# A change to a kernel

A Trainium2 kernel in raw Bass. Each change is traced through the code before it is run; then its result is given, and at the end why.

## The inputs

From the reference program:

~~~python
kernel_name = 'mk_seq_postln_d1_jaxref_r4_b59cee'
_drawn_inputs = setup_inputs
def setup_inputs(seed: int=0):
    np.random.seed(seed)
    _w = jnp.asarray
    def _L0_attn_setup():
        import jax, jax.numpy as jnp
        import numpy as np
        IN_FEATURES = 512
        HEAD_NUM = 64
        D = IN_FEATURES // HEAD_NUM
        SCALE = float(np.sqrt(D))
        key = jax.random.key(seed)
        ks = jax.random.split(key, 9)
        F = IN_FEATURES
        x = jax.random.normal(ks[0], (4, 256, F), dtype=jnp.float32)
        w = lambda k: jax.random.normal(k, (F, F), dtype=jnp.float32) * 0.02
        b = lambda k: jax.random.normal(k, (F,), dtype=jnp.float32) * 0.01
        return {'x': x, 'Wq': w(ks[1]), 'bq': b(ks[2]), 'Wk': w(ks[3]), 'bk': b(ks[4]), 'Wv': w(ks[5]), 'bv': b(ks[6]), 'Wo': w(ks[7]), 'bo': b(ks[8])}
    _L0_attn_in = _L0_attn_setup()
    def _L0_ffn_setup():
        import jax, jax.numpy as jnp
        import numpy as np
        TOPK = 6
        CAP = 256
        ROUTE_SCALE = 1.0
        key = jax.random.key(seed)
        k = jax.random.split(key, 6)
        B, T, C = (2, 512, 512)
        E, H, HS = (64, 64, 128)
        std = 0.01
        return {'x': jax.random.normal(k[0], (B, T, C), jnp.float32), 'w_gate': jax.random.normal(k[1], (C, E), jnp.float32) * std, 'w_shared_up': jax.random.normal(k[2], (C, 2 * HS), jnp.float32) * std, 'w_shared_down': jax.random.normal(k[3], (HS, C), jnp.float32) * std, 'w_up': jax.random.normal(k[4], (E, C, 2 * H), jnp.float32) * std, 'w_down': jax.random.normal(k[5], (E, H, C), jnp.float32) * std}
    _L0_ffn_in = _L0_ffn_setup()
    _d = {'L0_attn_x': _L0_attn_in['x'], 'L0_attn_Wq': _L0_attn_in['Wq'], 'L0_attn_bq': _L0_attn_in['bq'], 'L0_attn_Wk': _L0_attn_in['Wk'], 'L0_attn_bk': _L0_attn_in['bk'], 'L0_attn_Wv': _L0_attn_in['Wv'], 'L0_attn_bv': _L0_attn_in['bv'], 'L0_attn_Wo': _L0_attn_in['Wo'], 'L0_attn_bo': _L0_attn_in['bo'], 'L0_ffn_w_gate': _L0_ffn_in['w_gate'], 'L0_ffn_w_shared_up': _L0_ffn_in['w_shared_up'], 'L0_ffn_w_shared_down': _L0_ffn_in['w_shared_down'], 'L0_ffn_w_up': _L0_ffn_in['w_up'], 'L0_ffn_w_down': _L0_ffn_in['w_down']}
    _x0 = _d['L0_attn_x']
    _d['L0_attn_x'] = jax.random.normal(jax.random.fold_in(jax.random.key(seed), 1), (1, 2048, 512), dtype=_x0.dtype)
    del _x0
    return _d
def setup_inputs(seed=0):
    import zlib
    import numpy as np
    out = dict(_drawn_inputs(seed))
    spreads = {}
    factors = {'L0_attn_Wq': 8.0,
     'L0_attn_bq': 8.0,
     'L0_attn_Wk': 8.0,
     'L0_attn_bk': 8.0,
     'L0_attn_Wv': 7.693,
     'L0_attn_bv': 8.0,
     'L0_attn_Wo': 6.288,
     'L0_attn_bo': 5.907,
     'L0_ffn_w_gate': 8.0,
     'L0_ffn_w_shared_up': 8.0,
     'L0_ffn_w_shared_down': 8.0,
     'L0_ffn_w_up': 8.0,
     'L0_ffn_w_down': 8.0}
    for name, (base, spread) in spreads.items():
        noise = np.random.default_rng([zlib.crc32(name.encode()), seed]).standard_normal(out[name].shape)
        drawn = base * np.exp(spread * noise) if base else spread * noise
        out[name] = jnp.asarray(drawn.astype(out[name].dtype))
    for name, factor in factors.items():
        out[name] = (out[name] * factor).astype(out[name].dtype)
    return out
~~~

## The kernel

This version passes the check below. Parts that the changes do not touch are left out, as marked.

~~~python
from contextlib import ExitStack
import numpy as np
import concourse.bass as bass
from concourse import mybir
F32 = mybir.dt.float32
F32R = mybir.dt.float32r
BF16 = mybir.dt.bfloat16
U32 = mybir.dt.uint32
ALU = mybir.AluOpType
ACT = mybir.ActivationFunctionType
AX = mybir.AxisListType
P = 128
BANK = 512
def ticks():
    now = [0]
    def to(n):
        while now[0] < n:
            now[0] += 1
            yield
# ... lines 20 to 24 left out
def build(nc, x, x_t, Wq, bq, Wk, bk, Wv, bv, Wo, bo, w_gate, w_sup, w_sdown, w_up, w_down, out):
    _, T, C = x.shape
    D = 64
    H = C // D
    SCALE = float(np.sqrt(8.0))
    E = w_gate.shape[2]
# ... lines 31 to 35 left out
    QC = 256
    QT = QC // P
    NCH = T // QC
# ... lines 39 to 45 left out
    with ctx:
        def sb(name, shape, dt=F32, stack=ctx):
            return stack.enter_context(nc.sbuf_tensor(name, shape, dt))
        def sem(name):
            return ctx.enter_context(nc.semaphore(name))
        def hbm(name, shape, dt=F32):
            return nc.dram_tensor(name, shape, dt).ap()
# ... lines 53 to 58 left out
        pv_acc = ctx.enter_context(nc.psum_tensor("pv_acc", [P, BANK], F32))
        misc = ctx.enter_context(nc.psum_tensor("misc", [P, BANK], F32))
        ident = sb("ident", [P, P])
# ... lines 62 to 79 left out
        q_hi.append(sb("q_hi1", [P, 2 * BANK], F32R, early))
        q_lo.append(sb("q_lo1", [P, 2 * BANK], F32R, early))
# ... lines 82 to 87 left out
        before = sb("before", [P, P], BF16, att)
# ... lines 89 to 91 left out
        row_min = sb("row_min", [P, 2, QT, 2], F32, att)
        row_sum = sb("row_sum", [P, 2, QT, 2], F32, att)
        row_total = sb("row_total", [P, QT], F32, att)
# ... lines 95 to 107 left out
        prob = sb("prob", [P, 2, QT, T], F32, att)
        p_hi = [sb(f"p_hi{i}", [P, 4, QC], F32R, att) for i in range(2)]
        p_lo = [sb(f"p_lo{i}", [P, 4, QC], F32R, att) for i in range(2)]
        q_stack = [sb(f"q_stack{i}", [P, 2, QC], F32R, att) for i in range(2)]
        scaled = sb("scaled", [P, QC], F32, att)
        moved = sb("moved", [P, QC], F32, att)
        feats = sb("feats", [P, H // 2, QC], F32, att)
        resid = [sb(f"resid{i}", [P, WITH], F32, att) for i in range(QT)]
# ... lines 116 to 136 left out
        row_inv = sb("row_inv", [P, QT, 2 * D], F32, att)
# ... lines 138 to 147 left out
        rows_behind = [sb(f"rows_behind_{part}", [P, KC, CAP], F32R, behind) for part in ("hi", "lo")]
# ... lines 149 to 152 left out
        up_pairs.append(sb(f"up_pair{NB // 2 - 1}", [P, 2, KC, 2 * HE]))
# ... lines 154 to 166 left out
        NP, ND = 13 + DEFER, 6
        rows_hi.append(sb("rows_hi2", [P, KC, CAP], F32R, moe))
        rows_lo.append(sb("rows_lo2", [P, KC, CAP], F32R, moe))
        up_pairs += [sb(f"up_pair{i}", [P, 2, KC, 2 * HE], F32, moe) for i in range(NB // 2, 11)]
        down_w += [sb(f"down_w{i}", [2 * HE, C], F32, moe) for i in range(NB // 2, ND)]
        up_pairs += [sb(f"up_pair{i}", [P, 2, KC, 2 * HE], F32, moe) for i in range(11, 13)]
        moe.close()
        rows_hi.append(rows_behind[0])
        rows_lo.append(rows_behind[1])
        LATE_ROWS = (0, 1, 3)
        NG, BY_PE = 7, 3
        got = [sb(f"got{i}", [P, TOPK, C]) for i in range(NG)]
        f_stats = hid[0][:, 0:12].rearrange("p (t n) -> p t n", t=2)
        f_mv = hid[0][:, 12:12 + 2 * NT].rearrange("p (t n) -> p t n", n=2)
        f_rstd, f_shift = (hid[0][:, 44 + i * NT:44 + (i + 1) * NT] for i in range(2))
        g_const, g_lo, g_vlo, g_join, g_bias, g_root, g_count = (sem(f"pool_{n}") for n in (
            "const", "p_lo", "v_lo", "join", "bias", "root", "count"))
        g_wlo, g_froot, v_uplo = sem("pool_up_lo"), sem("pool_final_root"), sem("dve_up_lo")
        p_k, p_q, p_v = (sem(f"pe_{n}") for n in ("k", "q", "v"))
        p_scores, p_turned, p_pv, p_spread = (sem(f"pe_{n}") for n in ("scores", "turned", "pv", "spread"))
# ... lines 187 to 193 stand in the diff
            "x_lo", "w_lo", "k_lo", "q_lo", "v_add", "v_lo"))
        v_min, v_lo, v_sum, v_inv, v_scaled, v_feats = (sem(f"dve_{n}") for n in (
            "min", "p_lo", "sum", "inverse", "evacuated", "feats"))
        v_resid, v_norm = sem("dve_resid"), sem("dve_norm")
        v_meas, v_route = [sem(f"dve_measure{j}") for j in range(2)], [sem(f"dve_route{j}") for j in range(2)]
        v_suplo, v_rlo, v_gate, v_hid, v_base = (sem(f"dve_{n}") for n in (
            "sup_lo", "rows_lo", "gate", "hid", "base"))
        v_acc, v_fin, a_out = sem("dve_acc"), sem("dve_final"), sem("act_out")
        a_diag, p_comb, v_rowat, v_code = sem("act_diag"), sem("pe_combined"), sem("dve_row_at"), sem("dve_code")
        d_x = [sem(f"dma_x{i}") for i in range(KC + 3)]
        d_w = [sem(f"dma_w{i}") for i in range(KC + 2)]
        d_bias, d_bv, d_once, d_wo, d_zero, d_sup = (sem(f"dma_{n}") for n in (
            "bias", "bv", "once", "wo", "zero", "sup"))
        d_qst, d_q = [sem(f"dma_q_store{i}") for i in range(2)], [sem(f"dma_q{i}") for i in range(2)]
        d_moved, d_feats, d_st, d_st_late = (sem(f"dma_{n}") for n in ("moved", "feats", "x1_store", "x1_store_late"))
        d_scat = [sem(f"dma_scatter{j}") for j in range(2)]
        d_resid = [sem(f"dma_resid{j}") for j in range(QT)]
        SH = NT // 2 - DEFER
        NI = SH + E
        for d in range(DEFER):
            unused = base[:, 2 * (SH - 1 + d):2 * (SH + d), :].rearrange("p t n -> p (t n)")
            up_pairs.append(unused.rearrange("p (g k h) -> p g k h", g=2, k=KC))
        d_r, d_up = [sem(f"dma_rows{b}") for b in range(NB)], [sem(f"dma_up{b}") for b in range(NP)]
        d_down = [sem(f"dma_down{b}") for b in range(ND)]
        d_yzero, d_fill = sem("dma_y_zero"), sem("dma_zero_block")
        d_y = [sem(f"dma_y{b}") for b in range(NY)]
        d_got = [sem(f"dma_got{i}") for i in range(NG)]
        d_last = [sem(f"dma_got_last{i}") for i in range(3)]
        d_o, v_last = sem("dma_out"), sem("dve_last")
        STEPS, LAG = 4, 6
        LAST = NCH * H * STEPS
# ... lines 225 to 239 left out
        for s in range(LAST + LAG):
            takes += ([("turn", s - LAG)] if s >= LAG else []) + ([("scores", s)] if s < LAST else [])
# ... lines 242 to 252 left out
        def wait_bank(e, take, bank):
# ... lines 254 to 266 left out
            elif kind == "turn" and n % 2:
                e.wait_ge(a_copy, n // 2 + 1)
# ... lines 269 to 315 left out
        AHEAD, K_ROUTE, END = NB - 1, 16, NCH - 1
        P0, P1 = 14, 38
# ... lines 318 to 329 left out
        def attention_over(e):
            e.wait_ge(p_scores, LAST)
            e.wait_ge(p_pv, LAST)
# ... lines 333 to 339 left out
        def head_used(e, h):
            e.wait_ge(p_scores, (END * H + h) * STEPS + STEPS)
# ... lines 342 to 347 left out
        def bank_of(c, j):
            return pv_acc if c == END and j else misc
        def after(n, part):
            return 3 * (n + LEAD) + part
# ... lines 352 to 371 left out
        def load_rows(e, n):
# ... lines 373 to 378 left out
            elif n >= SH:
                rows_free(e, b, n - SH)
                if n < SH + NB:
                    for j in range(2):
                        e.wait_ge(d_scat[j], 16 * TOPK * NCH)
# ... lines 384 to 390 left out
        def load_up(e, pair):
# ... lines 392 to 396 left out
            elif pair >= NB // 2:
                attention_over(e)
                if pair == 10:
                    head_out(e, NCH * H - 1)
                if 11 <= pair < 13:
                    e.wait_ge(p_proj, 2 * NCH)
# ... lines 403 to 406 left out
                if pair == 12:
                    for j in range(2):
                        e.wait_ge(v_route[j], K_ROUTE * NCH)
# ... lines 410 to 414 left out
        def load_down(e, pair):
            b = pair % ND
            if pair < ND:
                attention_over(e)
                if pair >= NB // 2:
                    head_out(e, NCH * H - 1)
# ... lines 421 to 423 left out
        LAST_TILE, BESIDE, PIECES = NT - 1, NT - 4, 3
        FINAL = [range(t, t + 2) for t in range(0, BESIDE, 2)] + [range(t, t + 1) for t in range(BESIDE, NT)]
        part_of = {u: n for n, part in enumerate(FINAL) for u in part}
# ... lines 427 to 441 left out
        def sync(e):
# ... lines 443 to 465 left out
            e.dma_start(zero_hbm.rearrange("p (u n) -> p u n", n=ZW), zeros[:, :].unsqueeze(1).to_broadcast(
# ... lines 467 to 469 left out
            for n in range(8):
                pair, g = divmod(n, 2)
                e.wait_ge(v_qlo, n + 1)
                for part, src in ((0, q_hi[g]), (1, q_lo[g])):
                    e.dma_start(q_hbm[pair, part, :, g * 2 * BANK:(g + 1) * 2 * BANK],
# ... lines 475 to 477 left out
            def load_q(m):
# ... lines 479 to 481 left out
                src = q_hbm[h // 2, :, (h % 2) * D:(h % 2 + 1) * D, c * QC:(c + 1) * QC].rearrange("s c q -> c s q")
                for half in (slice(0, D), slice(D, P)):
# ... lines 484 to 494 left out
            def chunk_end(c):
# ... lines 496 to 498 left out
                yield from to(P1)
                store_x1(2 * c + 1, 1)
                yield from to(P1 + 30)
            def load_resid(c, j):
# ... lines 503 to 507 left out
                e.dma_start(rows_of_chunk(c, j), x_tiles[c * QT + j]).then_inc(d_resid[j], 16)
            def load_for_shared(s):
# ... lines 510 to 512 left out
                elif s == 23:
                    for j in range(QT):
# ... lines 515 to 523 left out
            for s in range(LAST + LAG + 2):
                if s < LAST and s % STEPS == STEPS - 1 and s // STEPS + 2 < NCH * H:
                    load_q(s // STEPS + 2)
                side_step(jobs)
                mv, uv = divmod(s - LAG - 1, STEPS)
                if mv >= 0 and uv == STEPS - 1:
                    e.wait_ge(v_scaled, mv + 1)
                    e.dma_start(moved[0:D, :], scaled[D:P, :]).then_inc(d_moved, 16)
                    if mv % H == H - 1 and mv // H < END:
                        jobs.append(chunk_end(mv // H))
                mj, uj = divmod(s - LAG - 2, STEPS)
                if mj >= 0 and uj == STEPS - 1 and mj % 2:
                    e.wait_ge(g_join, mj + 1)
                    e.dma_start(feats[D:P, (mj % H) // 2, :], moved[0:D, :]).then_inc(d_feats, 16)
# ... lines 538 to 541 left out
                load_for_shared(s - END * H * STEPS)
                if s == STEPS:
                    e.wait_ge(v_vadd, NS)
                    e.dma_start(wo_sb[:, :, :], Wo[:, :, :]).then_inc(d_wo, 16)
                elif 2 * STEPS <= s < 2 * STEPS + E - Z_EARLY:
                    zero_disp(range(Z_EARLY + s - 2 * STEPS, Z_EARLY + s - 2 * STEPS + 1))
# ... lines 548 to 589 left out
        def gpsimd(e):
            e.memset(ident[:, :], 0.0).then_inc(g_const, 1)
            e.wait_ge(g_const, 1)
            e.affine_select(out=ident[:, :], in_=ident[:, :], compare_op=ALU.not_equal, fill=1.0, base=0,
# ... lines 594 to 605 left out
            for g in range(NS):
                e.wait_ge(a_vhi, 2 * g + 2)
                src = v_plain[g % 2][:, 0, :].rearrange("p (h c) -> p h c", h=H)
                e.tensor_tensor(v_pair[:, 2 * g, :, D:P], src, v_pair[:, 2 * g, :, 0:D].bitcast(F32),
# ... lines 610 to 624 left out
                    e.wait_ge(v_code, 2 * c + j + 1)
                e.indirect_dma_start(
                    disp_hbm, bass.IndirectOffsetOnAxis(scat[j][:, k:k + 1], 0), sent_of_chunk(c, j), None,
                    bounds_check=E * CAP - 1, oob_is_err=False).then_inc(d_scat[j], 16)
            def chunk_end(c):
                to = ticks()
                yield from to(10)
                root(c, 0)
                yield from to(P0 + 1)
                root(c, 1)
                yield from to(P0 + 15)
                count(c, 0)
                yield from to(P1)
                e.wait_ge(v_route[0], K_ROUTE * c + 12)
                if c == 0:
                    e.wait_ge(d_zero, 16 * E)
                scatter(c, 0, 0)
                scatter(c, 0, 1)
                yield from to(P1 + 2)
                scatter(c, 0, 2)
                scatter(c, 0, 3)
# ... lines 646 to 652 stand in the diff
                    if k == 0:
                        e.wait_ge(v_route[1], K_ROUTE * c + 12)
                    scatter(c, 1, k)
                    scatter(c, 1, k + 1)
            def last_end(c):
                to = ticks()
                yield from to(after(-1, 1))
                root(c, 0)
                root(c, 1)
                yield from to(after(0, 0))
                count(c, 0)
                for j in range(2):
                    yield from to(after(0, 1 + j))
                    e.wait_ge(v_route[j], K_ROUTE * c + 12)
                    for k in range(TOPK):
                        scatter(c, j, k)
            jobs = []
            for s in range(LAST + LAG + 2):
                r = s - LAG
                if 0 <= r < LAST and r % 2:
                    m, u = divmod(r, STEPS)
                    e.wait_ge(a_copy, r // 2 + 1)
                    e.tensor_tensor(p_lo[1][:, 2:4, :], prob[:, m % 2, :, (4 * u + 2) * P:(4 * u + 4) * P],
                                    p_hi[1][:, 2:4, :].bitcast(F32), ALU.subtract).then_inc(g_lo, 1)
                side_step(jobs)
                mv, uv = divmod(s - LAG - 1, STEPS)
                if mv >= 0 and uv == STEPS - 1 and mv % H == H - 1 and mv // H < END:
                    jobs.append(chunk_end(mv // H))
# ... lines 681 to 684 left out
                if s - END * H * STEPS in (31, 33):
                    bias_resid(END, (s - END * H * STEPS - 31) // 2)
                mj, uj = divmod(s - LAG - 2, STEPS)
                if mj >= 0 and uj == STEPS - 1:
# ... lines 689 to 691 left out
                    target = moved[0:D, :] if mj % 2 else feats[0:D, (mj % H) // 2, :]
                    e.tensor_tensor(target, scaled[0:D, :], moved[0:D, :], ALU.add).then_inc(g_join, 1)
# ... lines 694 to 720 left out
            for n, part in enumerate(FINAL):
                tiles = slice(part.start, part.stop)
                if LAST_TILE in part:
# ... lines 724 to 727 left out
                e.tensor_tensor(f_rstd[:, tiles], f_mv[:, tiles, 1], half_neg[:, :].to_broadcast([P, len(part)]),
# ... lines 729 to 731 left out
        def scalar(e):
            def split_weights(i):
# ... lines 734 to 737 left out
                e.activation(w_hi[m % 2][:, ks, :], w_raw[m][:, ks, :], ACT.Copy).then_inc(a_whi, 1)
            def split_x(i):
                g, ks = x_piece(i)
                e.wait_ge(d_x[i], 16)
                e.activation(x_hi[:, 4 * g:4 * g + 4, ks, :].rearrange("p t k q -> p k t q"),
                             x_raw[g][:, ks, :].rearrange("p k (t q) -> p k t q", t=4), ACT.Copy).then_inc(a_xhi, 1)
# ... lines 744 to 748 left out
            for n in range(8):
# ... lines 750 to 753 left out
                for odd in range(2):
                    hi = slice(odd * D, (odd + 1) * D)
# ... lines 756 to 770 left out
            for g in range(NS):
# ... lines 772 to 775 left out
                for t in range(2):
                    e.activation(v_pair[:, 2 * g + t, :, 0:D],
                                 v_plain[g % 2][:, t, :].rearrange("p (h c) -> p h c", h=H),
                                 ACT.Copy).then_inc(a_vhi, 1)
            constants_in(e)
            def flip_x1(c, j):
# ... lines 782 to 786 left out
                e.activation(routing_of(c, j).x1_t[:, :, :], bank_of(c, j)[:, :].rearrange("p (k q) -> p k q", k=KC),
                             ACT.Copy).then_inc(a_x1t, 1)
# ... lines 789 to 792 left out
            def chunk_end(c):
# ... lines 794 to 798 left out
                yield from to(P1 + 2)
                flip_x1(c, 1)
                yield from to(P1 + 4)
                raise_score(c, 1)
                yield from to(P1 + 30)
            def last_end(c):
                to = ticks()
                yield from to(after(-1, 2))
                flip_x1(c, 0)
                raise_score(c, 0)
                yield from to(after(0, 1))
                flip_x1(c, 1)
                yield from to(after(0, 2))
                raise_score(c, 1)
            jobs = []
            for s in range(LAST + LAG + 2):
                r = s - LAG
                m, u = divmod(r, STEPS)
                if 0 <= r < LAST:
# ... lines 818 to 820 left out
                        e.wait_ge(p_pv, r - 1)
                    for half in range(2):
                        two = slice(2 * half, 2 * half + 2)
                        e.wait_ge(p_turned, 2 * r + half + 1)
                        e.activation(p_hi[b][:, two, :], view[:, two, :], ACT.Copy).then_inc(a_phi, 1)
                    if u % 2:
                        e.activation(prob[:, m % 2, :, (4 * u + 2) * P:(4 * u + 4) * P], view[:, 2:4, :],
                                     ACT.Copy).then_inc(a_copy, 1)
                side_step(jobs)
                mv, uv = divmod(s - LAG - 1, STEPS)
                if mv >= 0 and uv == STEPS - 1 and mv % H == H - 1 and mv // H < END:
                    jobs.append(chunk_end(mv // H))
                if s == LAST + 4:
                    e.wait_ge(d_sup, 32)
                    head_used(e, H - 1)
                    e.activation(sup_hi[:, :, :], sup_w[:, :, :], ACT.Copy).then_inc(a_suphi, 1)
                if 3 <= s < LAST + 3:
                    me, ue = divmod(s - 3, STEPS)
                    half, j = divmod(ue, QT)
                    e.wait_ge(v_min, 4 * me + 2 + j + 1)
                    keys = prob[:, me % 2, j, half * HALF:(half + 1) * HALF]
# ... lines 842 to 847 stand in the diff
                for f in flips_at(n):
                    e.wait_ge(p_flip, f + 1)
                    if f >= LEAD:
                        e.wait_ge(p_up, f - LEAD + 1)
                    e.activation(rows_hi[f % LEAD][:, :, :],
                                 slot_of_take("flip", f)[:, :].rearrange("p (k q) -> p k q", k=KC),
                                 ACT.Copy).then_inc(a_rhi, 1)
                for g in split_at(n):
                    e.wait_ge(d_up[g // 2 % NP], 16 * (g // 2 // NP + 1))
                    if g >= NU:
                        e.wait_ge(p_up, SH + g - NU + 1)
                    e.activation(up_hi[g % NU][:, :, :], up_w(g), ACT.Copy).then_inc(a_uphi, 1)
                side_step(jobs)
                i = n + 1
                if 0 <= i < NI:
                    o = i % 2
                    width, gate = up_parts(i)[:2]
                    e.wait_ge(p_up, i + 1)
                    if i >= 2:
                        e.wait_ge(v_hid, i - 1)
                    if i < SH:
# ... lines 869 to 872 left out
                for i in outputs_at(n):
                    e.wait_ge(p_down, y_pair(i))
                    y_free(e, i)
                    e.activation(y_out[i % NY][:, :, :],
                                 slot_of_take("down", i)[:, :].rearrange("p (t n) -> p t n", t=2),
                                 ACT.Copy).then_inc(a_y, 1)
                side_step(jobs)
            for d in range(DEFER):
                e.wait_ge(p_flip, NI + d + 1)
                e.wait_ge(p_up, NI)
                e.activation(rows_hi[LATE_ROWS[d]][:, :, :],
                             slot_of_take("flip", NI + d)[:, :].rearrange("p (k q) -> p k q", k=KC),
                             ACT.Copy).then_inc(a_rhi, 1)
# ... lines 886 to 890 left out
            def make_diag(u):
                if u >= 2:
                    e.wait_ge(p_comb, u - 1)
                for i, k in enumerate(by_pe(u)):
                    e.activation(diag(u, i), ident[:, :], ACT.Copy, scale=weight_of[:, u, k:k + 1]).then_inc(a_diag, 1)
# ... lines 896 to 916 left out
        def up_parts(n):
# ... lines 918 to 921 left out
            bank = (pv_acc, misc)[odd]
            return HE, bank[0:HE, 0:CAP], bank[HE:2 * HE, 0:CAP], hid[pair % 2][odd * HE:(odd + 1) * HE, :]
        def vector(e):
# ... lines 925 to 942 left out
            for n in range(8):
                g, pair = divmod(n, H // 2)
                tok = slice(g * 2 * BANK, (g + 1) * 2 * BANK)
                for odd in range(2):
                    h, hi, lo = 2 * pair + odd, slice(odd * D, (odd + 1) * D), slice((1 - odd) * D, (2 - odd) * D)
# ... lines 948 to 963 left out
            def add_v(g):
# ... lines 965 to 968 left out
                e.tensor_tensor(v_plain[g % 2][:, :, :],
                                slot_of_take("v", g)[:, :].rearrange("p (t n) -> p t n", t=2),
                                bv_all.unsqueeze(1).to_broadcast([P, 2, C]), ALU.add).then_inc(v_vadd, 1)
            def low_v(g):
                e.wait_ge(a_vhi, 2 * g + 2)
                e.tensor_tensor(v_pair[:, 2 * g + 1, :, D:P],
                                v_plain[g % 2][:, 1, :].rearrange("p (h c) -> p h c", h=H),
                                v_pair[:, 2 * g + 1, :, 0:D].bitcast(F32), ALU.subtract).then_inc(v_vlo, 1)
# ... lines 977 to 998 left out
            def score_experts(c, j):
# ... lines 1000 to 1003 left out
                e.reciprocal(own.score[:, :], own.score[:, :]).then_inc(done, 1)
            def choose(c, j):
# ... lines 1006 to 1012 left out
            def mark(c, j):
# ... lines 1014 to 1016 left out
                e.tensor_tensor(
                    own.onehot[:, :, :], iota_e[:, :].unsqueeze(1).to_broadcast([P, TOPK, E]),
                    own.top_f[:, :].unsqueeze(2).to_broadcast([P, TOPK, E]), ALU.is_equal).then_inc(done, 1)
            def mark_any(c, j):
# ... lines 1021 to 1026 left out
            def write_codes(c, j):
# ... lines 1028 to 1030 left out
            def pick_rank(c, j):
                own, done = routing_of(c, j), v_route[j]
                e.wait_ge(p_rank, 2 * c + j + 1)
                e.tensor_tensor(own.onehot[:, :, :], own.onehot[:, :, :],
                                bank_of(c, j)[:, 0:E].unsqueeze(1).to_broadcast([P, TOPK, E]),
                                ALU.mult).then_inc(done, 1)
            def find_place(c, j):
# ... lines 1038 to 1040 left out
            def find_slots(c, j):
                own, done, at = routing_of(c, j), v_route[j], K_ROUTE * c
                e.wait_ge(done, at + 9)
                e.tensor_scalar(own.over[:, :], own.place[:, :], float(CAP), float(SKIP), ALU.is_ge,
                                ALU.mult).then_inc(done, 1)
                e.scalar_tensor_tensor(out=own.slot_f[:, :], in0=own.top_f[:, :], scalar=float(CAP),
                                       in1=own.place[:, :], op0=ALU.mult, op1=ALU.add).then_inc(done, 1)
                e.wait_ge(done, at + 11)
                e.wait_ge(d_scat[j], 16 * TOPK * c)
                e.tensor_tensor(scat[j][:, :], own.slot_f[:, :], own.over[:, :], ALU.add).then_inc(done, 1)
            def sum_top(c, j):
                own, done, at = routing_of(c, j), v_route[j], K_ROUTE * c
                e.tensor_reduce(own.top_sum[:, :], own.top[:, 0:TOPK], AX.X, ALU.add).then_inc(done, 1)
                e.wait_ge(done, at + 13)
                e.reciprocal(own.top_sum[:, :], own.top_sum[:, :]).then_inc(done, 1)
            def share(c, j):
                own, done, at = routing_of(c, j), v_route[j], K_ROUTE * c
                e.wait_ge(done, at + 14)
                e.tensor_scalar(own.top[:, 0:TOPK], own.top[:, 0:TOPK], own.top_sum[:, 0:1], None,
                                ALU.mult).then_inc(done, 1)
            def keep_weights(c, j):
                own = routing_of(c, j)
                e.wait_ge(v_route[j], K_ROUTE * c + 15)
# ... lines 1064 to 1079 stand in the diff
                yield from to(after(-1, 0))
                weigh(NCH * H // 2 - 1)
                yield from to(after(-1, 1))
                add_resid(c, 0)
                measure(c, 0)
                normalize(c, 0)
                add_resid(c, 1)
                measure(c, 1)
                for j, choice, slots in ((0, after(-1, 2), after(-1, 2)), (1, after(0, 1), after(0, 2))):
                    yield from to(choice)
                    if j == 0:
                        normalize(c, 1)
                    for part in (score_experts, choose, mark, mark_any, write_codes):
                        part(c, j)
                    yield from to(slots)
                    for part in (pick_rank, find_place, find_slots):
                        part(c, j)
                yield from to(after(1, 1))
                for j in range(2):
                    for part in (sum_top, share, keep_weights):
                        part(c, j)
            def chunk_end(c):
# ... lines 1102 to 1113 left out
                yield from to(P1)
                normalize(c, 1)
                yield from to(P1 + 4)
                keep_weights(c, 0)
                yield from route(c, 1, to, P1)
                yield from to(P1 + 28)
                keep_weights(c, 1)
                yield from to(P1 + 30)
            jobs = []
            for s in range(LAST + LAG + 2):
                side_step(jobs)
                r = s - LAG
                m, u = divmod(r, STEPS)
                if 0 <= r < LAST:
                    b = u % 2
                    view = slot_of_take("turn", r)[:, :].rearrange("p (t q) -> p t q", t=4)
                    for half in range(2 - u % 2):
                        two = slice(2 * half, 2 * half + 2)
                        e.wait_ge(a_phi, 2 * r + half + 1)
                        e.tensor_tensor(p_lo[b][:, two, :], view[:, two, :], p_hi[b][:, two, :].bitcast(F32),
                                        ALU.subtract).then_inc(v_lo, 1)
                mv, uv = divmod(s - LAG - 1, STEPS)
                if mv >= 0 and uv == STEPS - 1:
                    e.wait_ge(p_pv, 4 * mv + 4)
                    if mv:
                        head_out(e, mv - 1)
                    e.tensor_copy(scaled[:, :], pv_acc[:, 0:QC]).then_inc(v_scaled, 1)
                    if mv % H == H - 1 and mv // H < END:
                        jobs.append(chunk_end(mv // H))
                if r >= 10 and r % 8 == 3:
                    weigh(r // 8 - 1)
                if s == LAST + 5:
                    e.wait_ge(a_suphi, 1)
                    e.tensor_tensor(sup_lo[:, :, :], sup_w[:, :, :], sup_hi[:, :, :].bitcast(F32),
                                    ALU.subtract).then_inc(v_suplo, 1)
                if s < LAST:
                    ms, us = divmod(s, STEPS)
                    half, j = divmod(us, QT)
                    e.wait_ge(p_scores, s + 1)
                    if ms >= 2:
                        e.wait_ge(p_turned, 2 * ((ms - 2) * 4 + 2 * half + 1) + 2)
                        e.wait_ge(g_lo, ((ms - 2) * 4 + 2 * half + 1) // 2 + 1)
                    if half:
                        e.wait_ge(v_min, s - 1)
                    first = row_min[:, ms % 2, j, 0:1] if half else 3.0e38
                    e.tensor_scalar(
                        prob[:, ms % 2, j, half * HALF:(half + 1) * HALF], slot_of_take("scores", s)[:, :],
                        -1.0 / SCALE, first, ALU.mult, ALU.min,
                        accum_out=row_min[:, ms % 2, j, half:half + 1]).then_inc(v_min, 1)
                if s < V_LATE:
                    low_v(NS - V_LATE - 1 + s)
                    add_v(NS - V_LATE + s)
                elif s == V_LATE + 1:
                    low_v(NS - 1)
# ... lines 1168 to 1181 stand in the diff
                e.wait_ge(p_down, n + 1)
                e.tensor_tensor(base[:, 2 * group:2 * group + 2, :],
                                slot_of_take("down", n)[:, :].rearrange("p (t n) -> p t n", t=2),
                                rows[rows_of_item(n)][:, :, 0:C], ALU.add).then_inc(v_base, 1)
            attention_over(e)
            jobs = [last_end(END)]
            for n in range(-LEAD, NI + 1):
                for f in flips_at(n):
                    e.wait_ge(a_rhi, f + 1)
                    e.tensor_tensor(rows_lo[f % LEAD][:, :, :],
                                    slot_of_take("flip", f)[:, :].rearrange("p (k q) -> p k q", k=KC),
                                    rows_hi[f % LEAD][:, :, :].bitcast(F32), ALU.subtract).then_inc(v_rlo, 1)
                    if f < SH or (f - SH) % 2 == 0:
                        continue
                    pair, b = (f - SH) // 2, rows_of_item(f - 1)
                    e.tensor_tensor(hit[pair % 2][:, :, :, :], rows_all[:, b:b + 2, :, C:WITH].bitcast(U32),
                                    code_of[:, 2 * pair:2 * pair + 2].unsqueeze(2).unsqueeze(3).to_broadcast(
                                        [P, 2, 2, TOPK]), ALU.bitwise_xor).then_inc(v_rowat, 1)
                    e.wait_ge(v_rowat, 2 * pair + 1)
                    e.tensor_reduce(row_at[:, 4 * pair:4 * pair + 4],
                                    hit[pair % 2][:, :, :, :].rearrange("p i t k -> p (i t) k"), AX.X,
# ... lines 1203 to 1256 left out
            for n, part in enumerate(FINAL):
                tiles, done = slice(part.start, part.stop), measured(n) - 2
                for u in part:
# ... lines 1260 to 1267 left out
                for u in part:
                    measure_out(u, done - 2 * (part.stop - u))
                e.wait_ge(v_fin, done)
                e.tensor_scalar(f_mv[:, tiles, 1], f_mv[:, tiles, 1], EPS, None, ALU.add).then_inc(v_fin, 1)
                if LAST_TILE in part:
# ... lines 1273 to 1277 left out
        def tensor(e):
            def three_products(dst, weights, moving, done=None, first=lambda k: None):
                for k in range(KC):
                    first(k)
                    for n, (a, b) in enumerate(((0, 0), (0, 1), (1, 0))):
                        made = e.matmul(dst, weights[a](k), moving[b](k), start=(k, n) == (0, 0),
                                        stop=(k, n) == (KC - 1, 2))
                if done is not None:
                    made.then_inc(done, 1)
# ... lines 1287 to 1320 left out
            misc_read, late_read = [], [(v_scaled, NCH * H)]
            def reads_of(c, j):
                return late_read if c == END and j else misc_read
            def wait_misc(reads=misc_read):
                if reads:
                    e.wait_ge(*reads[-1])
            def out_project(c, j):
                e.wait_ge(d_wo, 16)
                e.wait_ge(v_feats, (c + 1) * H // 2)
                wait_misc(reads_of(c, j))
                for k in range(KC):
                    made = e.matmul(bank_of(c, j)[:, :], feats[:, k, j * P:(j + 1) * P], wo_sb[:, k, :],
                                    start=k == 0, stop=k == KC - 1)
                made.then_inc(p_proj, 1)
                reads_of(c, j).append((v_resid, 2 * c + j + 1))
            def turn_x1(c, j):
                e.wait_ge(v_norm, 2 * c + j + 1)
                wait_misc(reads_of(c, j))
                for k in range(KC):
                    made = e.transpose(bank_of(c, j)[:, k * P:(k + 1) * P], rows_of_chunk(c, j)[:, k * P:(k + 1) * P],
                                       ident[:, :])
                made.then_inc(p_x1t, 1)
                reads_of(c, j).append((a_x1t, 2 * c + j + 1))
            def gate_scores(c, j):
                wait_misc(reads_of(c, j))
                for k in range(KC):
                    made = e.matmul(bank_of(c, j)[:, 0:E], routing_of(c, j).x1_t[:, k, :], wg_sb[:, k, :],
                                    start=k == 0, stop=k == KC - 1)
                made.then_inc(p_gate, 1)
                reads_of(c, j).append((a_score, 2 * c + j + 1))
            def rank(c, j):
                bank = bank_of(c, j)
                e.wait_ge(v_route[j], K_ROUTE * c + 7)
                e.wait_ge(g_count, 2 * c + j)
                wait_misc(reads_of(c, j))
                e.matmul(bank[:, 0:E], before[:, :], routing_of(c, j).picked[:, :], start=True, stop=False)
# ... lines 1357 to 1372 stand in the diff
                turn_x1(c, 0)
                yield from to(after(0, 0))
                gate_scores(c, 0)
                yield from to(after(0, 1))
                turn_x1(c, 1)
                rank(c, 0)
                yield from to(after(0, 2))
                gate_scores(c, 1)
                yield from to(after(1, 1))
                rank(c, 1)
            def chunk_end(c):
                to = ticks()
                yield from to(7)
                out_project(c, 0)
                yield from to(11)
                out_project(c, 1)
                for j, start in ((0, P0), (1, P1)):
                    yield from to(start + 1)
# ... lines 1391 to 1397 stand in the diff
            for s in range(LAST + LAG + 2):
                r = s - LAG
                m, u = divmod(r, STEPS)
                if 0 <= r < LAST:
                    view = slot_of_take("turn", r)[:, :].rearrange("p (t q) -> p t q", t=4)
                    wait_bank(e, ("turn", r), 0)
                    wait_bank(e, ("turn", r), 1)
                    e.wait_ge(a_exp, 4 * m + 2 * (u // 2) + 2)
                    for t in range(4):
                        for j in range(QT):
                            made = e.transpose(view[:, t, j * P:(j + 1) * P],
                                               prob[:, m % 2, j, (4 * u + t) * P:(4 * u + t + 1) * P], ident[:, :])
                        if t % 2:
                            made.then_inc(p_turned, 1)
                if s < LAST:
                    ms, us = divmod(s, STEPS)
                    half, j = divmod(us, QT)
                    slot, qs = slot_of_take("scores", s), q_stack[ms % 2]
                    e.wait_ge(d_q[ms % 2], 32 * (ms // 2 + 1))
                    for n in range(2):
                        wait_bank(e, ("scores", s), n)
                        keys = slice(half * HALF + n * BANK, half * HALF + (n + 1) * BANK)
                        for part in range(2):
                            made = e.matmul(slot[:, n * BANK:(n + 1) * BANK], qs[:, part, j * P:(j + 1) * P],
                                            k_stack[:, ms % H, keys], start=part == 0, stop=part == 1)
# ... lines 1423 to 1430 stand in the diff
                if rv >= 0 and rv < LAST:
                    b = uv % 2
                    if rv == 0:
                        e.wait_ge(a_vhi, 2 * NS)
                        e.wait_ge(v_vlo, NS)
                        e.wait_ge(g_vlo, NS)
                    if uv == 0 and mv:
                        e.wait_ge(v_scaled, mv)
                    for t in range(4):
                        if t % 2 == 0:
                            e.wait_ge(a_phi, 2 * rv + t // 2 + 1)
                            if uv % 2 and t == 2:
                                e.wait_ge(g_lo, rv // 2 + 1)
                            else:
                                e.wait_ge(v_lo, lo_count(rv, t // 2))
                        kt = 4 * uv + t
                        for part, src in enumerate((p_hi[b], p_lo[b])):
# ... lines 1448 to 1453 stand in the diff
            def flip(f):
                view = slot_of_take("flip", f)[:, :].rearrange("p (k t q) -> p k t q", k=KC, t=2)
                if f == SH - 1:
                    e.wait_ge(v_norm, NT)
                else:
                    rows_in(e, f)
                wait_bank(e, ("flip", f), 0)
                wait_bank(e, ("flip", f), 1)
                for k in range(KC):
                    for t in range(2):
                        made = e.transpose(view[:, k, t, :], rows[rows_of_item(f)][:, t, k * P:(k + 1) * P], ident[:, :])
                made.then_inc(p_flip, 1)
            def rows_split(b):
                return [lambda k: rows_hi[b][:, k, :], lambda k: rows_lo[b][:, k, :]]
            def shared_up(i, b):
                e.wait_ge(v_rlo, i + 1)
                e.wait_ge(v_suplo, 1)
                wait_bank(e, ("up", i), 0)
                wait_bank(e, ("up", i), 1)
                for half in range(2):
                    cols = slice(half * HS, (half + 1) * HS)
                    three_products(slot_of_take("up", i)[:, half * CAP:(half + 1) * CAP],
                                   [lambda k: sup_hi[:, k, cols], lambda k: sup_lo[:, k, cols]], rows_split(b),
                                   p_up if half else None)
            def expert_up(i):
# ... lines 1479 to 1481 left out
                else:
                    wait_misc((late_read, misc_read)[(i - SH) % 2])
                low_made(e, i - SH)
                w = (i - SH) % NU
                three_products((pv_acc, misc)[(i - SH) % 2][:, 0:CAP],
                               [lambda k: up_hi[w][:, k, :], lambda k: up_lo[w][:, k, :]], rows_split(i % LEAD), p_up)
            def shared_down(n):
# ... lines 1489 to 1492 left out
                for t in range(2):
                    made = e.matmul(slot[:, t * BANK:(t + 1) * BANK], hid[n % 2][:, t * P:(t + 1) * P],
                                    sdown_w[:, :], start=True, stop=True)
                made.then_inc(p_down, 1)
            def expert_down(items):
# ... lines 1498 to 1503 left out
                for t in range(2):
                    for i in items:
                        at = slice((i - SH) % 2 * HE, ((i - SH) % 2 + 1) * HE)
                        made = e.matmul(slot_of_take("down", i)[:, t * BANK:(t + 1) * BANK],
                                        hid[pair % 2][at, t * P:(t + 1) * P], down_w[pair % ND][at, :],
                                        start=True, stop=True)
                        if t:
                            made.then_inc(p_down, 1)
# ... lines 1512 to 1536 left out
            for u in range(NT):
                if u >= 6:
                    e.wait_ge(v_acc, acc_before(u - 6) + 1)
                if u < BESIDE:
                    e.matmul(comb(u), ident[:, :], base[:, u, :], start=True, stop=False)
                for i, k in enumerate(by_pe(u)):
                    got_in(e, u, k)
                    e.wait_ge(a_diag, diag_before(u) + i + 1)
                    made = e.matmul(comb(u), diag(u, i), got[u % NG][:, k, :], start=i == 0 and u >= BESIDE,
                                    stop=k == by_pe(u)[-1])
                made.then_inc(p_comb, 1)
# ... lines 1548 to 1559 left out
def kernel(**inputs):
# ... lines 1561 to 1566 left out
    def pass_in(name, a):
        a = np.ascontiguousarray(a)
        arrays[name] = a
        args.append(nc.dram_tensor(name, a.shape, mybir.dt.from_np(a.dtype), kind="ExternalInput").ap())
# ... lines 1571 to 1581 left out
    for i, (shape, dtype) in enumerate(_OUTS):
        dt = mybir.dt.from_np(np.dtype(dtype))
        args.append(nc.dram_tensor(f"out_{i}", shape, dt, kind="ExternalOutput").ap())
# ... lines 1585 to 1587 left out
~~~

## The check

Each version is built for the chip and then run in the instruction-level simulator with its race detector on. The run must end, and the outputs must be finite and agree with the reference within bounds. A version can fail by a data race, a semaphore race, a deadlock, NaN or inf, wrong values, a read of memory that it has not written, or a refusal by the build. The simulator fills memory that was never written with NaN and refuses most reads of bytes that still belong to an earlier tile.

## Change 1, to the kernel above

~~~diff
--- before.py
+++ after.py
@@ -187,7 +187,7 @@
         p_proj, p_x1t, p_gate, p_rank = (sem(f"pe_{n}") for n in ("proj", "x1_turned", "gate", "rank"))
         p_flip, p_up, p_down = (sem(f"pe_{n}") for n in ("rows_turned", "up", "down"))
         a_xhi, a_whi, a_khi, a_qhi, a_vhi = (sem(f"act_{n}") for n in ("x_hi", "w_hi", "k_hi", "q_hi", "v_hi"))
-        a_exp, a_phi, a_copy = (sem(f"act_{n}") for n in ("exp", "p_hi", "p_copy"))
+        a_exp, a_phi, a_copy, a_inv = (sem(f"act_{n}") for n in ("exp", "p_hi", "p_copy", "inverse"))
         a_x1t, a_score = sem("act_x1_turned"), sem("act_score")
         a_suphi, a_rhi, a_uphi, a_gate, a_y = (sem(f"act_{n}") for n in ("sup_hi", "rows_hi", "up_hi", "gate", "y"))
         v_xlo, v_wlo, v_klo, v_qlo, v_vadd, v_vlo = (sem(f"dve_{n}") for n in (
@@ -646,7 +646,7 @@
                 yield from to(P1 + 4)
                 scatter(c, 0, 4)
                 scatter(c, 0, 5)
-                yield from to(P1 + 17)
+                yield from to(P1 + 15)
                 count(c, 1)
                 for k in range(0, TOPK, 2):
                     yield from to(P1 + (20 if c < END - 1 else 48) + k)
@@ -842,6 +842,12 @@
                     e.activation(keys, keys, ACT.Exp, bias=row_min[:, me % 2, j, 1:2], scale=-1.0,
                                  accum_out=row_sum[:, me % 2, j, half:half + 1]).then_inc(a_exp, 1)
                 side_step(jobs)
+                if 0 <= r < LAST and u == 3:
+                    e.wait_ge(v_inv, m + 1)
+                    if m >= 2:
+                        e.wait_ge(p_spread, m // 2)
+                    e.activation(row_inv[:, :, m % 2 * D:(m % 2 + 1) * D],
+                                 row_total[:, :].unsqueeze(2).to_broadcast([P, QT, D]), ACT.Copy).then_inc(a_inv, 1)
             attention_over(e)
             jobs = [last_end(END)]
             for n in range(-LEAD, NI + 1):
@@ -1064,16 +1070,15 @@
                 e.scalar_tensor_tensor(out=weight_of[:, 2 * c + j, :], in0=own.place[:, :], scalar=float(CAP),
                                        in1=own.top[:, 0:TOPK], op0=ALU.is_lt, op1=ALU.mult).then_inc(v_route[j], 1)
             def route(c, j, clock, start):
-                for tick, part in ((6, score_experts), (8, choose), (10, mark), (12, mark_any), (15 + 2 * j, pick_rank),
-                                   (16 + 2 * j, write_codes), (17 + 2 * j, find_place), (19 + 2 * j, find_slots),
-                                   (21 + 2 * j, sum_top), (23 + 2 * j, share)):
+                for tick, part in ((6, score_experts), (8, choose), (10, mark), (12, mark_any), (15, pick_rank),
+                                   (16, write_codes), (17, find_place), (19, find_slots), (21, sum_top), (23, share)):
                     yield from clock(start + tick)
                     part(c, j)
             def weigh(pair):
                 e.wait_ge(g_join, 2 * pair + 2)
                 e.wait_ge(d_feats, 16 * (pair + 1))
                 e.wait_ge(p_spread, pair + 1)
-                e.tensor_tensor(feats[:, pair % (H // 2), :], feats[:, pair % (H // 2), :], misc[:, 0:QC],
+                e.tensor_tensor(feats[:, pair % (H // 2), :], feats[:, pair % (H // 2), :], pv_acc[:, QC:2 * QC],
                                 ALU.mult).then_inc(v_feats, 1)
             def last_end(c):
                 to = ticks()
@@ -1168,14 +1173,11 @@
                 if 0 <= r < LAST and u == 2:
                     e.wait_ge(a_exp, 4 * m + 4)
                     if m:
-                        e.wait_ge(v_inv, m)
+                        e.wait_ge(a_inv, m)
                     e.tensor_tensor(row_total[:, :], row_sum[:, m % 2, :, 0], row_sum[:, m % 2, :, 1],
                                     ALU.add).then_inc(v_sum, 1)
                     e.wait_ge(v_sum, m + 1)
-                    if m >= 2:
-                        e.wait_ge(p_spread, m // 2)
-                    e.reciprocal(row_inv[:, :, m % 2 * D:(m % 2 + 1) * D],
-                                 row_total[:, :].unsqueeze(2).to_broadcast([P, QT, D])).then_inc(v_inv, 1)
+                    e.reciprocal(row_total[:, :], row_total[:, :]).then_inc(v_inv, 1)
                 side_step(jobs)
             def add_base(n):
                 group = group_of(n)
@@ -1357,16 +1359,14 @@
                 e.matmul(bank[:, 0:E], ones_bf[:, :], count_so_far[:, :], start=False, stop=True).then_inc(p_rank, 1)
                 reads_of(c, j).append((v_route[j], K_ROUTE * c + 8))
             def spread(pair):
-                e.wait_ge(v_inv, 2 * pair + 2)
-                wait_misc()
+                e.wait_ge(a_inv, 2 * pair + 2)
+                if pair:
+                    e.wait_ge(v_feats, pair)
                 for j in range(QT):
-                    made = e.transpose(misc[:, j * P:(j + 1) * P], row_inv[:, j, :], ident[:, :])
+                    made = e.transpose(pv_acc[:, QC + j * P:QC + (j + 1) * P], row_inv[:, j, :], ident[:, :])
                 made.then_inc(p_spread, 1)
-                misc_read.append((v_feats, pair + 1))
             def last_end(c):
                 to = ticks()
-                yield from to(after(-1, 0))
-                spread(NCH * H // 2 - 1)
                 yield from to(after(-1, 1))
                 out_project(c, 0)
                 out_project(c, 1)
@@ -1391,7 +1391,7 @@
                     turn_x1(c, j)
                     yield from to(start + 3)
                     gate_scores(c, j)
-                    yield from to(start + 14 + 2 * j)
+                    yield from to(start + 14)
                     rank(c, j)
                 yield from to(P1 + 30)
             jobs = []
@@ -1423,8 +1423,6 @@
                     made.then_inc(p_scores, 1)
                     if s < V_LATE:
                         make_v(NS - V_LATE + s)
-                if r >= 10 and r % 8 == 2:
-                    spread(r // 8 - 1)
                 side_step(jobs)
                 rv = s - LAG - 1
                 mv, uv = divmod(rv, STEPS)
@@ -1448,6 +1446,8 @@
                             made = e.matmul(pv_acc[:, 0:QC], v_pair[:, kt, mv % H, :], src[:, t, :],
                                             start=kt == 0 and part == 0, stop=kt == NT - 1 and part == 1)
                     made.then_inc(p_pv, 1)
+                    if uv == STEPS - 1 and mv % 2:
+                        spread(mv // 2)
                     if uv == STEPS - 1 and mv % H == H - 1 and mv // H < END:
                         jobs.append(chunk_end(mv // H))
                 side_step(jobs)
~~~

### Trace

1. The diff, hunk by hunk.
 - A new semaphore `a_inv` is made on the scalar side.
 - gpsimd `count(c, 1)` moves from tick P1+17 to P1+15.
 - scalar, at `u == 3`, gains a broadcast copy from `row_total` into a half of `row_inv`, incrementing `a_inv`.
 - `route` loses its `2 * j` delays, and `weigh` reads `pv_acc[:, QC:2 * QC]` in place of `misc[:, 0:QC]`.
 - vector takes the reciprocal in place on `row_total`, and its wait on `v_inv` becomes one on `a_inv`.
 - `spread` writes `pv_acc[:, QC:...]`, waits on `a_inv` and `v_feats`, and drops `wait_misc` and its `misc_read` entry.
 - `rank` moves to start+14.
 - The call of `spread` moves to just after the last PV matmul of each odd head.

2. `a_inv` counting. scalar runs the copy at r = 4m+3 and the count becomes m+1. For m = 0 it waits `v_inv >= 1`, which vector posts at r = 2. vector's sum for m = 1 waits `a_inv >= 1`, so `row_total` is not overwritten while the copy of head 0 reads it. `e.wait_ge(v_sum, m + 1)` orders the in-place reciprocal behind the sum. All values rise one per head on one engine; no count can be met by another increment.

3. Does `row_inv` get rewritten under a transpose? Heads 0 and 1 fill columns 0:64 and 64:128. Head 2 waits `p_spread >= 1`, head 3 also waits 1, head 4 waits 2. `spread(0)` reads both halves after `a_inv >= 2`. Head 2's overwrite therefore comes after `spread(0)`; closed by `e.wait_ge(p_spread, m // 2)`.

4. Deadlock. LAG is 6. `spread(p)` is issued at mv = 2p+1, uv = 3, so rv = 8p+7 and s = 8p+14. Its `a_inv` value 2p+2 comes from scalar at s = 8p+13. Its `v_feats >= p` comes from `weigh(p-1)` at r = 8p+3, s = 8p+9. scalar for m = 2 is at s = 17 and needs `spread(0)` from s = 14. `weigh(0)` is at r = 11, s = 17, needing `spread(0)` at s = 14 and the joins of s = 15. The last spread has rv = LAST-1, s = LAST+6, inside `range(LAST + LAG + 2)`; the last weigh stays in `last_end`. No circular wait shows.

5. Operand rules. The scalar copy is SBUF to SBUF, fp32, [P, 2, 64], its source broadcast along the last dim. `weigh` has one PSUM input and one SBUF input. The transposes write 128 columns each at 256 and 384, ending at 512: one 2 KiB bank. Legal.

6. Accumulation state. A `start=True` matmul clears the bits of the whole bank, and a transpose into `pv_acc` shares that bank with the PV group. `spread` is issued after the matmul with `kt == NT - 1` and `stop=True`, before the next head's `start=True`. PE matmuls complete in program order, so no group is open across the transpose. The next start clears bits, not the data in columns 256:512. The sums survive.

7. Can the two uses of the `pv_acc` bank meet on different engines? After head 1, `made.then_inc(p_pv, 1)` brings `p_pv` to 8. vector is released by `e.wait_ge(p_pv, 4 * mv + 4)` = 8 and runs `e.tensor_copy(scaled[:, :], pv_acc[:, 0:QC])`, a read of that bank on all 128 partitions. PE goes on at once to `spread(0)`, whose waits are `a_inv >= 2` only, since `if pair:` skips the other. It writes `pv_acc[:, QC:...]`, same bank and quadrants. `v_scaled` is not among its waits.

8. Does another wait bring that order in? For pair 1, `spread(1)` waits `a_inv >= 4` and `v_feats >= 1`. `v_feats` 1 comes from `weigh(0)` at r = 11, whereas the evacuation of head 3 is at r = 16, later on vector. `a_inv` 4 depends on `v_inv` 4, from vector at r = 14, also before r = 16. Nothing orders them, in the first trip or the middle ones; the last pair is the same.

9. The second meeting: `weigh(0)` reads `pv_acc[:, QC:2 * QC]` at r = 11, after `v_scaled` reached 2. PE's head 2 PV writes `pv_acc[:, 0:QC]`, needing `v_scaled >= 2` and its `a_phi`, `v_lo`, `g_lo`. Head 2's matmuls for uv = 2 at s = 17 need nothing from `weigh(0)`. They write the bank while vector may read it; `v_feats` is waited for only at the next spread.

10. The columns are disjoint, so no byte is shared. The Trainium skill page on PSUM states that a TensorE write and a VectorE access in one bank × 32-partition quadrant at once raise `PSUM_COLLISION`, disjoint columns included, and that software must guard by bank. The old code kept `spread` in `misc` behind `wait_misc()`, with `v_feats` appended for the next writer; those guards left with the move. Whether the detector judges by bank is not shown in the code; the check names a bank conflict only as a kind of race.

11. The end of attention. scalar's last read of `row_total` follows its last `a_phi` on that queue, and `p_pv` = LAST does not show that this read has finished. The printed waits of `attention_over` are on `p_scores` and `p_pv`. What later overlays `row_total`, and lines 333 to 339, are left out, so this second suspicion stays undecided.

12. The moved ticks. `rank(c, 1)` still waits on `v_route[j]` and `g_count`; `pick_rank` still waits on `p_rank`; `find_slots` still waits on `d_scat`. In the vector order, `pick_rank` remains the eighth increment, as `K_ROUTE * c + 8` needs. `misc` keeps its list for the remaining writers. `out_project(END, 1)` into `pv_acc` waits for every `v_feats`, so the last `weigh` is over by then.

13. Weighing. The counts, lifetimes in the loop and arithmetic hold. The first fault met is the unordered pair `spread(0)` write against the `scaled` evacuation in the one bank `pv_acc`, followed by `weigh` against the next head's PV matmuls. Both should recur for every pair. The forecast is a PSUM bank conflict, with some room for a detector that goes by bytes.

Verdict before the run: it fails with a data race (chance of passing: 35 in 100).

### Result

The version failed with a data race.

~~~text
PsumBankConflict: PSUM bank conflict (core 0): DVE READ(pv_acc) and the earlier PE WRITE(pv_acc) both use PSUM bank 6, partitions 0-31, and nothing orders them: the earlier instruction is PE instruction #774 and engine DVE is only synchronized with PE instructions through #772.
Prior Instruction I-11100 :  PE Matmult out=[dt.float32@pv_acc_set+384:[[512, 128], [1, 128]]] in=[dt.float32@ident_set:[[128, 128], [1, 128]], dt.float32@row_inv_set+128:[[256, 128], [1, 128]]] start_tensor_calc=True stop_tensor_calc=True is_transpose=True tile_size=(128, 128) tile_position=(0, 0)  update:S[pe_spread]++1
Current Instruction I-6114 : DVE TensorCopy wait:S[pool_join]>=1 out=[dt.float32@scaled_set:[[256, 128], [1, 256]]] in=[dt.float32@pv_acc_set:[[512, 128], [1, 256]]]  update:S[dve_evacuated]++1
~~~

## Trying a fix

Step 7 found this fault: PE #774 is the `j == 1` transpose of `spread(0)` (`pv_acc_set+384`, `row_inv_set+128`), met by the `scaled` evacuation, while DVE knows PE only through #772. A repair that keeps `spread` in `pv_acc` must order that pair, and also keep `weigh` out of step 9's next PV writes.

~~~diff
--- before.py
+++ after.py
@@ -189,4 +189,5 @@
         a_xhi, a_whi, a_khi, a_qhi, a_vhi = (sem(f"act_{n}") for n in ("x_hi", "w_hi", "k_hi", "q_hi", "v_hi"))
         a_exp, a_phi, a_copy, a_inv = (sem(f"act_{n}") for n in ("exp", "p_hi", "p_copy", "inverse"))
+        v_spread = sem("dve_spread")
         a_x1t, a_score = sem("act_x1_turned"), sem("act_score")
         a_suphi, a_rhi, a_uphi, a_gate, a_y = (sem(f"act_{n}") for n in ("sup_hi", "rows_hi", "up_hi", "gate", "y"))
@@ -846,5 +847,5 @@
                     e.wait_ge(v_inv, m + 1)
                     if m >= 2:
-                        e.wait_ge(p_spread, m // 2)
+                        e.wait_ge(v_feats, m // 2)
                     e.activation(row_inv[:, :, m % 2 * D:(m % 2 + 1) * D],
                                  row_total[:, :].unsqueeze(2).to_broadcast([P, QT, D]), ACT.Copy).then_inc(a_inv, 1)
@@ -1079,5 +1080,9 @@
                 e.wait_ge(d_feats, 16 * (pair + 1))
                 e.wait_ge(p_spread, pair + 1)
-                e.tensor_tensor(feats[:, pair % (H // 2), :], feats[:, pair % (H // 2), :], pv_acc[:, QC:2 * QC],
+                factor = pv_acc[:, QC:2 * QC]
+                if pair < NCH * H // 2 - 1:
+                    e.wait_ge(v_spread, pair + 1)
+                    factor = row_inv[:, :, :].rearrange("p j n -> p (j n)")
+                e.tensor_tensor(feats[:, pair % (H // 2), :], feats[:, pair % (H // 2), :], factor,
                                 ALU.mult).then_inc(v_feats, 1)
             def last_end(c):
@@ -1141,7 +1146,12 @@
                 if mv >= 0 and uv == STEPS - 1:
                     e.wait_ge(p_pv, 4 * mv + 4)
+                    if mv % 2:
+                        e.wait_ge(p_spread, mv // 2 + 1)
                     if mv:
                         head_out(e, mv - 1)
                     e.tensor_copy(scaled[:, :], pv_acc[:, 0:QC]).then_inc(v_scaled, 1)
+                    if mv % 2 and mv < NCH * H - 1:
+                        e.tensor_copy(row_inv[:, :, :], pv_acc[:, QC:2 * QC].rearrange(
+                            "p (j n) -> p j n", j=QT)).then_inc(v_spread, 1)
                     if mv % H == H - 1 and mv // H < END:
                         jobs.append(chunk_end(mv // H))
@@ -1435,4 +1445,8 @@
                     if uv == 0 and mv:
                         e.wait_ge(v_scaled, mv)
+                        if mv >= 2:
+                            e.wait_ge(v_spread, mv // 2)
+                    if uv == STEPS - 1:
+                        e.wait_ge(a_inv, mv + 1)
                     for t in range(4):
                         if t % 2 == 0:
~~~

The evacuation now follows `p_spread`, and the spread values leave for the spent `row_inv` before the next PV group, so no `weigh` in the loop reads the bank. The last one still does, ahead of `out_project`. The `a_inv` wait before the last PV step also covers step 11's `row_total` read. The new edges should not form a circle: scalar waits for `weigh` only after its own `a_phi`. Left-out overlays and the semaphore total remain risks. Chance of passing: 77 in 100.

The patched version passed the check.

The run confirms the patched order in the simulator; the version was not run on a chip. Both bank conflicts are cured, with `spread` still out of `misc`. The evacuation of an odd head can no longer overlap `spread`, and after every odd head but the last a second copy out of `pv_acc` now stands before the next head's PV. The `a_inv` wait in each head's last PV step can matter for step 11 only at the last head, and whether it matters there rests on left-out lines. No run tested it alone, so it is unproven.

## Why change 1 failed

The rule that decides comes from the message and from the Trainium skill's PSUM page: two engines must not use one PSUM bank and 32-partition quadrant unordered, even at disjoint columns. In the first kernel, during the head loop, `pv_acc` held only the PV groups and their evacuation, which take turns through `p_pv` and `v_scaled`.

A chip would be harmed if the two overlap: the page reports the collision error for such pairs and mostly wrong data for colliding readers. This kernel was not run there.

The trace in hindsight. Step 7 decided it, and step 8 rightly found no other order. Two clauses are false, without weight for the forecast. Step 10 says that the check names a bank conflict, but the printed check lists a data race and names no bank conflict. Step 13 says that both conflicts should recur for every pair, but the last pair's `weigh` runs in `last_end`, after all PV matmuls, so the second conflict has no next head there. The message settles the doubt of step 10: the checker goes by bank and partitions, not by columns.

Step 9's second conflict is real by the printed waits but was not reached. The patched version closes it: PE waits for `v_spread` before the next pair's PV, and `weigh` reads `row_inv` for all pairs but the last.

Step 11 rested on left-out lines and stays open for the failing version. In the patched version PE waits for `a_inv` before its last PV step, so `p_pv` at LAST covers scalar's read of `row_total`. Step 12 also leaned on unprinted routing bodies for its eighth increment.

To carry over. When a change moves a TensorE result into free columns of a PSUM bank already in use, list every other engine's access to that bank and quadrant, and check that waits, direct or through a chain, order each pair, the next trip's accesses included, whatever the columns.
